# A change to a kernel

A Trainium2 kernel in raw Bass. Each change is traced through the code before it is run; then its result is given, and at the end why.

## The inputs

From the reference program:

~~~python
kernel_name = 'mk_recurrent_d1_jaxref_r8_bbd420'
_drawn_inputs = setup_inputs
def setup_inputs(seed: int=0):
    np.random.seed(seed)
    _w = jnp.asarray
    def _L0_attn_setup():
        import jax, jax.numpy as jnp
        import numpy as np
        B, S, E, H, Dh = (2, 256, 128, 16, 64)
        key = jax.random.key(seed)
        ks = jax.random.split(key, 8)
        w = 0.02
        return {'x': jax.random.normal(ks[0], (B, S, E), jnp.float32), 'Wq': jax.random.normal(ks[1], (H, Dh, E), jnp.float32) * w, 'bq': jax.random.normal(ks[2], (H, Dh), jnp.float32) * w, 'Wk': jax.random.normal(ks[3], (H, Dh, E), jnp.float32) * w, 'bk': jax.random.normal(ks[4], (H, Dh), jnp.float32) * w, 'Wv': jax.random.normal(ks[5], (H, Dh, E), jnp.float32) * w, 'bv': jax.random.normal(ks[6], (H, Dh), jnp.float32) * w, 'proj': jax.random.normal(ks[7], (H * Dh, E), jnp.float32) * w}
    _L0_attn_in = _L0_attn_setup()
    def _L0_ffn_setup():
        import jax, jax.numpy as jnp
        import numpy as np
        INT4_QMAX = 7.0
        def simulate_quantize_int4(w):
            scale = jnp.max(jnp.abs(w)) / INT4_QMAX
            q = jnp.clip(jnp.round(w / scale), -8.0, 7.0)
            return q * scale
        key = jax.random.key(seed)
        k_x, k_w, k_bias, k_a, k_b = jax.random.split(key, 5)
        d_in, features, rank = (128, 128, 16)
        x = jax.random.normal(k_x, (4, 1024, d_in), dtype=jnp.float32)
        kernel = jax.random.normal(k_w, (d_in, features), dtype=jnp.float32)
        bias = jax.random.normal(k_bias, (features,), dtype=jnp.float32)
        a = jax.random.normal(k_a, (d_in, rank), dtype=jnp.float32) * (1.0 / np.sqrt(d_in))
        b = jax.random.normal(k_b, (rank, features), dtype=jnp.float32) * 0.01
        return {'x': x, 'kernel': kernel, 'bias': bias, 'a': a, 'b': b}
    _L0_ffn_in = _L0_ffn_setup()
    _d = {'L0_attn_x': _L0_attn_in['x'], 'L0_attn_Wq': _L0_attn_in['Wq'], 'L0_attn_bq': _L0_attn_in['bq'], 'L0_attn_Wk': _L0_attn_in['Wk'], 'L0_attn_bk': _L0_attn_in['bk'], 'L0_attn_Wv': _L0_attn_in['Wv'], 'L0_attn_bv': _L0_attn_in['bv'], 'L0_attn_proj': _L0_attn_in['proj'], 'L0_ffn_kernel': _L0_ffn_in['kernel'], 'L0_ffn_bias': _L0_ffn_in['bias'], 'L0_ffn_a': _L0_ffn_in['a'], 'L0_ffn_b': _L0_ffn_in['b']}
    _x0 = _d['L0_attn_x']
    _d['L0_attn_x'] = jax.random.normal(jax.random.fold_in(jax.random.key(seed), 1), (4, 1024, 128), dtype=_x0.dtype)
    del _x0
    return _d
def setup_inputs(seed=0):
    import zlib
    import numpy as np
    out = dict(_drawn_inputs(seed))
    spreads = {}
    factors = {'L0_attn_Wq': 8.0,
     'L0_attn_bq': 8.0,
     'L0_attn_Wk': 8.0,
     'L0_attn_bk': 8.0,
     'L0_attn_Wv': 4.568,
     'L0_attn_bv': 4.16,
     'L0_attn_proj': 3.116,
     'L0_ffn_kernel': 3.774,
     'L0_ffn_bias': 8.0,
     'L0_ffn_a': 8.0,
     'L0_ffn_b': 8.0}
    for name, (base, spread) in spreads.items():
        noise = np.random.default_rng([zlib.crc32(name.encode()), seed]).standard_normal(out[name].shape)
        drawn = base * np.exp(spread * noise) if base else spread * noise
        out[name] = jnp.asarray(drawn.astype(out[name].dtype))
    for name, factor in factors.items():
        out[name] = (out[name] * factor).astype(out[name].dtype)
    return out
~~~

## The kernel

This version passes the check below.

~~~python
import math
import concourse.bass as bass
from concourse import mybir
from contextlib import ExitStack
F32 = mybir.dt.float32
F32R = mybir.dt.float32r
F16 = mybir.dt.float16
BF16 = mybir.dt.bfloat16
ALU = mybir.AluOpType
ACT = mybir.ActivationFunctionType
AX = mybir.AxisListType
P = 128
B, S, E = 4, 1024, 128
H, D = 16, 64
HP = H // 2
T = S // P
HALF = 4 * P
R = 16
EPS = 1e-5
SCALE = float(D) ** 0.5
QMAX, QMIN = 7.0, -8.0
ROUND = 1.5 * 2.0 ** 23
LOW = -3.0e38
PIECES = [[(0, 0, 4)], [(1, 1, 3), (3, 3, 1)], [(2, 2, 2)],
          [(0, 4, 4)], [(1, 4, 4)], [(2, 4, 4)], [(3, 4, 4)], [(4, 4, 4)], [(5, 5, 3), (7, 7, 1)], [(6, 6, 2)]]
NPC = len(PIECES)
FIRST_OF, LAST_OF = {0: 0, 1: 3}, {0: 2, 1: 9}
MASKED = [k for k in range(NPC) if any(j == s for j, s, _ in PIECES[k])]
MAXES = [(i, 0, P * (i + 1), True) for i in range(4)]
for _i in range(4, T):
    MAXES += [(_i, 0, HALF, False), (_i, HALF, P * (_i - 3), True)]
NMX = len(MAXES)
SPLIT_LAG = 1
LAG = 4
SLOTS = 4
PART_SLOTS = 5
SPLIT_ON_DVE = ()
GAIN = 32.0
UNITS = B * HP
BODY = range(1, 1 + B)
LOOPS = (UNITS - 1) // B
REST = range(1 + B * LOOPS, UNITS)
SILU_AT = (14, 15, 17)
QK_AT = (0, 3, 5, 7)
def unit_items(u):
    items = []
    for k in range(2 * NPC):
        items.append(("score", u, k))
        if u + 1 < UNITS and k >= 8:
            items.append(("max", u + 1, 2 * (k - 8)))
        for kind, lag in (("split", SPLIT_LAG), ("pv", LAG)):
            if k >= lag:
                items.append((kind, u, k - lag))
            elif u:
                items.append((kind, u - 1, 2 * NPC + k - lag))
        if k == 1:
            items.append(("maxT", u, 1))
        if k == 4 and u:
            items.append(("zT", u - 1, 1))
        if k == 6 and u:
            items.append(("proj", u - 1, 0))
        if u == 0:
            items += FIRST_UNIT.get(k, [])
        if k == 12:
            items.append(("gate", u, 0))
        if k in SILU_AT:
            items.append(("silu", u, SILU_AT.index(k)))
        if k == 19:
            items.append(("gateT", u, 0))
        if k == 18:
            items.append(("zT", u, 0))
        if u + 1 < UNITS:
            if k in QK_AT:
                items.append(("qk", u + 1, QK_AT.index(k)))
            if k in (8, 9):
                items.append(("v", u + 1, k - 8))
            if k in (10, 11):
                items.append(("v2", u + 1, k - 10))
            if k in (12, 13):
                items.append(("v3", u + 1, k - 12))
            if k >= 8:
                items.append(("max", u + 1, 2 * (k - 8) + 1))
            if k == 16:
                items.append(("maxT", u + 1, 0))
        if u % B == 2 and u + 2 < UNITS and k in (9, 11):
            items.append(("w", u + 2, (k - 9) // 2))
    return items
PRE = [("stats", 0, 0), ("w", 0, 0), ("w", 0, 1), ("norm", 0, 0), ("stats", 0, 1), ("xT", 0, 0), ("xT", 0, 1)]
PRE += [("qk", 0, n) for n in range(4)] + [("v", 0, 0), ("v", 0, 1), ("v2", 0, 0), ("v2", 0, 1), ("v3", 0, 0), ("v3", 0, 1)]
PRE += [("max", 0, n) for n in range(NMX)] + [("maxT", 0, 0)]
PRE += [("norm", 0, 1), ("xT", 0, 2), ("xT", 0, 3)] + [("max", 0, n) for n in range(NMX, 2 * NMX)]
FIRST_UNIT = {2: [("stats", 0, 2)], 3: [("norm", 0, 2)], 5: [("xT", 0, 4)], 7: [("xT", 0, 5)],
              8: [("stats", 0, 3), ("gk", 0, 0)], 9: [("norm", 0, 3), ("gk", 0, 1)], 10: [("gk", 0, 2), ("xT", 0, 6)],
              11: [("gk", 0, 3), ("xT", 0, 7)]}
TAIL = [("split", UNITS - 1, 2 * NPC - n) for n in range(SPLIT_LAG, 0, -1)]
TAIL += [("pv", UNITS - 1, 2 * NPC - n) for n in range(LAG, 0, -1)]
TAIL += [("zT", UNITS - 1, 1), ("proj", UNITS - 1, 0)]
TURN_KINDS = ("qk", "v", "maxT", "zT", "proj", "w", "gate", "gateT", "xT", "gk")
TURNS = [x for x in PRE + [y for u in range(UNITS) for y in unit_items(u)] + TAIL if x[0] in TURN_KINDS]
LOOP_TURN = TURNS.index(next(x for x in unit_items(1) if x[0] in TURN_KINDS))
PERIOD = sum(x[0] in TURN_KINDS for u in BODY for x in unit_items(u))
assert PERIOD % 2 == 0
PER_PAIR = ("w",)
def attention_kernel(nc, x, Wq, bq, Wk, bk, Wv, bv, proj, kern, bias, lora_a, lora_b, out):
    x_t = x.rearrange("b (t p) e -> p (b t) e", p=P)
    w_rows = [w.rearrange("h d e -> (h d) e") for w in (Wq, Wk, Wv)]
    b_cols = [w.rearrange("h d -> d h") for w in (bq, bk)]
    bv_row = bv.rearrange("h d -> (h d)").rearrange("(a n) -> a n", a=1)
    ctx = ExitStack()
    with ctx:
        def sb(name, shape, dt=F32):
            return ctx.enter_context(nc.sbuf_tensor(name, shape, dt))
        x_sb = sb("x_sb", [P, B * T, E])
        xn = sb("xn", [P, B * T, E])
        gate_sb = sb("gate_sb", [P, E])
        out_sb = sb("out_sb", [P, 2, E])
        xT_hi = sb("xT_hi", [P, B * S], F32R)
        xT_lo = sb("xT_lo", [P, B * S], F32R)
        w_nat = sb("w_nat", [P, 3, E])
        wT_hi = sb("wT_hi", [P, 3 * P], F32R)
        wT_lo = sb("wT_lo", [P, 3 * P], F32R)
        b_all = sb("b_all", [D, 2, H])
        b_act = sb("b_act", [D, 2, 2])
        b_dve = sb("b_dve", [D, 2, 2])
        bv_all = sb("bv_all", [P, H * D])
        bv_cur = sb("bv_cur", [P, P])
        pj = sb("pj", [P, HP * E])
        QA = sb("QA", [P, 2, 2, S], F32R)
        KA = sb("KA", [P, 2, 2, S], F32R)
        QB = sb("QB", [D + 1, 2, 2, S], F32R)
        KB = sb("KB", [D + 1, 2, 2, S], F32R)
        V1 = sb("V1", [P, 2, T, 2, D + 1], BF16)
        V23 = sb("V23", [P, 2, 2, T, 2, D], BF16)
        v_sb = sb("v_sb", [P, 2, HALF])
        v_rest = sb("v_rest", [P, 2, HALF])
        probs = sb("probs", [P, SLOTS, HALF])
        p_hi = sb("p_hi", [P, PART_SLOTS, HALF], F16)
        p_lo = sb("p_lo", [P, PART_SLOTS, HALF], F16)
        z = sb("z", [P, 4, 2, P])
        zT = sb("zT", [P, 8, 2, D])
        mx = sb("mx", [P, 2, 12])
        neg_max = sb("neg_max", [T, 2, P], F32R)
        rden = sb("rden", [P, 2, 4])
        causal = sb("causal", [P, HALF])
        ident = sb("ident", [P, P])
        gw_hi = sb("gw_hi", [P, P], F32R)
        gw_lo = sb("gw_lo", [P, P], F32R)
        g_bias = sb("g_bias", [P, 1])[:, :]
        g_exp = sb("g_exp", [P, P])
        g_den = sb("g_den", [P, P])
        gT = sb("gT", [P, P])
        stats = sb("stats", [P, B * T, 6])
        mv = sb("mv", [P, B * T, 2])
        kw = sb("kw", [P, P])[:, :]
        kw_q = sb("kw_q", [P, P])[:, :]
        kw_sum = sb("kw_sum", [P, P])[:, :]
        la = sb("la", [P, R])[:, :]
        laT = sb("laT", [R, P])[:, :]
        lb = sb("lb", [R, P])[:, :]
        kmax = sb("kmax", [P, 8])[:, :]
        minus_half = sb("minus_half", [P, T])[:, :]
        ones_row = sb("ones_row", [1, P])[:, :]
        kmax_row = sb("kmax_row", [1, 8])[:, :]
        bank = [ctx.enter_context(nc.psum_tensor(f"bank{i}", [P, HALF], F32)) for i in range(8)]
        score_ps, max_ps, z_ps, turn_ps = bank[0:2], bank[2:4], bank[4:6], bank[6:8]
        count = {}
        def sem(name, per, span=1, weight=1, lead=0):
            count[name] = (ctx.enter_context(nc.semaphore(name)), per, span, weight, lead)
            return name
        scores_ready = sem("scores_ready", 2 * NPC)
        probs_used = sem("probs_used", 2 * NPC)
        maxes_ready = sem("maxes_ready", 2 * NMX)
        turns = dict(qk=4, v=2, maxT=2, zT=2, proj=1, w=2, gate=1, gateT=1, xT=2 * B, gk=4)
        turn_ready = {k: sem(f"{k}_ready", n, span=B if k in PER_PAIR else 1) for k, n in turns.items()}
        probs_ready = sem("probs_ready", 2 * NPC)
        p_hi_ready = sem("p_hi_ready", 2 * NPC)
        v1_ready = sem("v1_ready", 2)
        v2_ready = sem("v2_ready", 2)
        hi_ready = sem("hi_ready", 4 * 2)
        zT_copied = sem("zT_copied", 2)
        w_hi_ready = sem("w_hi_ready", 2, span=B)
        xT_hi_ready = sem("xT_hi_ready", 2 * B)
        g_abs_ready = sem("g_abs_ready", 1)
        g_exp_ready = sem("g_exp_ready", 1)
        gate_stored = sem("gate_stored", 1)
        lo_ready = sem("lo_ready", 4)
        v_stored = sem("v_stored", 2)
        v_rest_ready = sem("v_rest_ready", 2)
        v3_ready = sem("v3_ready", 2)
        maxes_used = sem("maxes_used", 2 * NMX)
        mx_ready = sem("mx_ready", 2)
        neg_max_ready = sem("neg_max_ready", 2)
        rden_ready = sem("rden_ready", 4)
        z_stored = sem("z_stored", 4)
        gated = sem("gated", 1, lead=1)
        out_ready = sem("out_ready", 1)
        w_lo_ready = sem("w_lo_ready", 2, span=B)
        xT_lo_ready = sem("xT_lo_ready", 2 * B)
        gk_used = sem("gk_used", 4)
        g_steps = sem("g_steps", 5)
        gT_ready = sem("gT_ready", 1)
        masked_ready = sem("masked_ready", 2 * len(MASKED))
        p_lo_ready = sem("p_lo_ready", 2 * NPC)
        qA_filled = sem("qA_filled", 1, weight=16)
        kB_filled = sem("kB_filled", 1, weight=16)
        max_row = [sem(f"max_row{h}", 1, weight=16) for h in range(2)]
        w_loaded = sem("w_loaded", 3, span=B, weight=16)
        out_written = [sem(f"out_written{par}", 1, span=2, weight=16, lead=1) for par in range(2)]
        def by_head(ap):
            return ap.rearrange("p (t h d) -> p t h d", t=4, h=2)
        def inc(ins, name):
            ins.then_inc(count[name][0], count[name][3])
        def wait(eng, name, hp, u, n):
            s, per, span, weight, lead = count[name]
            fixed = (u // span * per + n + lead) * weight
            if isinstance(hp, int):
                assert hp == 0
                if fixed > 0:
                    eng.wait_ge(s, fixed)
            else:
                assert fixed > 0, (name, u, n)
                eng.wait_ge(s, hp * (B // span * per * weight) + fixed)
        def freed(turn):
            kind, u, n = turn
            name = {"qk": lo_ready, "v": v_stored, "maxT": neg_max_ready, "zT": zT_copied, "proj": gated,
                    "w": w_lo_ready, "gate": g_steps, "gateT": gate_stored, "xT": xT_lo_ready, "gk": gk_used}[kind]
            return name, u, n + 1
        def turn_bank(turn):
            return turn_ps[(TURNS.index(turn) - LOOP_TURN) % 2]
        def run(eng, item):
            for x in PRE + unit_items(0):
                item(0, *x)
            with eng.Fori(0, LOOPS) as hp:
                for u in BODY:
                    for x in unit_items(u):
                        item(hp, *x)
            for u in REST:
                for x in unit_items(u):
                    item(0, *x)
            for x in TAIL:
                item(0, *x)
        s_x = [ctx.enter_context(nc.semaphore(f"x_loaded{b}")) for b in range(B)]
        names = ("consts_loaded", "pj_loaded", "gw_loaded", "ident_zero", "ident_ready", "causal_ready", "ones_ready", "pow_ready", "var_eps_done",
                 "fixed_ready", "stats_done", "mv_done", "rstd_done", "xn_done",
                 "kmax_ready", "kmax_row_ready", "gw_step", "gw_ready", "max_seen", "probs_seen",)
        s = {n: ctx.enter_context(nc.semaphore(n)) for n in names}
        block = ctx.enter_context(nc.Block())
        @block.sync
        def _(sp):
            sp.dma_start(x_sb[:, 0:T, :], x_t[:, 0:T, :]).then_inc(s_x[0], 16)
            sp.dma_start(b_all[:, 0, :], b_cols[0], allow_slow_non_contiguous=True).then_inc(s["consts_loaded"], 16)
            sp.dma_start(b_all[:, 1, :], b_cols[1], allow_slow_non_contiguous=True).then_inc(s["consts_loaded"], 16)
            sp.dma_start(bv_all[:, :], bv_row.partition_broadcast(P)).then_inc(s["consts_loaded"], 16)
            for b in range(1, B):
                sp.dma_start(x_sb[:, b * T:(b + 1) * T, :], x_t[:, b * T:(b + 1) * T, :]).then_inc(s_x[b], 16)
            sp.dma_start(pj[:, :].rearrange("p (c e) -> p c e", e=E), proj.rearrange("(c p) e -> p c e", p=P)).then_inc(s["pj_loaded"], 16)
            def item(hp, kind, u, n):
                par = u % 2
                if (kind, n) == ("qk", 1):
                    wait(sp, hi_ready, hp, u, 4)
                    inc(sp.dma_start(QA[D:P, par, :, :].bitcast(F32), QA[0:D, par, :, :].bitcast(F32)), qA_filled)
                elif (kind, n) == ("qk", 3):
                    wait(sp, hi_ready, hp, u, 8)
                    inc(sp.dma_start(KB[0:D, par, :, :].bitcast(F32), KA[0:D, par, :, :].bitcast(F32)), kB_filled)
                elif kind == "maxT":
                    wait(sp, neg_max_ready, hp, u, n + 1)
                    inc(sp.dma_start(QB[D:D + 1, par, n, :].bitcast(F32), neg_max[:, n, :].bitcast(F32)), max_row[n])
                elif kind == "proj":
                    wait(sp, out_ready, hp, u, 1)
                    inc(sp.dma_start(out[u % B, bass.ds((hp + u // B) * P, P), :], out_sb[:, par, :]), out_written[par])
            for name in out_written:
                sp.sem_inc(count[name][0], 16)
            run(sp, item)
            for name in out_written:
                wait(sp, name, 0, UNITS, 0)
        @block.gpsimd
        def _(pool):
            def load_pair(pair):
                for i, w in enumerate(w_rows):
                    inc(pool.dma_start(w_nat[:, i, :], w[bass.ds(pair * P, P), :]), w_loaded)
            load_pair(0)
            pool.dma_start(kw, kern).then_inc(s["gw_loaded"], 16)
            pool.dma_start(la, lora_a).then_inc(s["gw_loaded"], 16)
            pool.dma_start(lb, lora_b).then_inc(s["gw_loaded"], 16)
            pool.dma_start(g_bias, bias.rearrange("(p a) -> p a", a=1)).then_inc(s["gw_loaded"], 16)
            pool.memset(minus_half, -0.5).then_inc(s["pow_ready"], 1)
            pool.memset(ident[:, :], 0.0).then_inc(s["ident_zero"], 1)
            pool.memset(causal[:, :], 0.0).then_inc(s["ident_zero"], 1)
            pool.wait_ge(s["ident_zero"], 2)
            pool.affine_select(out=ident[:, :], in_=ident[:, :], compare_op=ALU.not_equal, fill=1.0, base=0,
                               pattern=[[-1, P]], channel_multiplier=1).then_inc(s["ident_ready"], 1)
            pool.affine_select(out=causal[:, HALF - P:HALF], in_=causal[:, HALF - P:HALF], compare_op=ALU.is_ge,
                               fill=LOW, base=0, pattern=[[-1, P]], channel_multiplier=1).then_inc(s["causal_ready"], 1)
            pool.memset(ones_row, 1.0).then_inc(s["ones_ready"], 1)
            for par in range(2):
                pool.memset(V1[:, par, :, :, D:D + 1], SCALE).then_inc(s["fixed_ready"], 1)
            pool.wait_ge(s["pow_ready"], 1)
            def item(hp, kind, u, n):
                if kind == "w" and n == 1:
                    wait(pool, turn_ready["w"], hp, u, 2)
                    load_pair((hp + u // B + 1) % HP)
                elif kind == "split" and n not in SPLIT_ON_DVE:
                    cols = P * sum(w for _, _, w in PIECES[n % NPC])
                    wait(pool, p_hi_ready, hp, u, n + 1)
                    inc(pool.tensor_tensor(out=p_lo[:, n % PART_SLOTS, 0:cols], in0=probs[:, n % SLOTS, 0:cols],
                                           in1=p_hi[:, n % PART_SLOTS, 0:cols], op=ALU.subtract), p_lo_ready)
                elif kind == "stats":
                    var = mv[:, n * T:(n + 1) * T, 1]
                    pool.wait_ge(s["var_eps_done"], n + 1)
                    pool.tensor_tensor(out=var, in0=var, in1=minus_half, op=ALU.pow).then_inc(s["rstd_done"], 1)
                elif kind == "score" and n % NPC in MASKED:
                    segments = PIECES[n % NPC]
                    slot = probs[:, n % SLOTS, :].rearrange("p (t n) -> p t n", n=P)
                    diag = slot[:, 0::3, :] if len(segments) == 2 else slot[:, 0:1, :]
                    wait(pool, probs_ready, hp, u, n + 1)
                    pool.sem_inc(s["probs_seen"], 1)
                    inc(pool.affine_select(out=diag, in_=diag, compare_op=ALU.is_ge, fill=0.0, base=0,
                                           pattern=[[0, len(segments)], [1, P]], channel_multiplier=-1), masked_ready)
            run(pool, item)
            wait(pool, w_loaded, 0, UNITS, 3)
        @block.scalar
        def _(act):
            act.wait_ge(s["consts_loaded"], 48)
            def item(hp, kind, u, n):
                turn, par = (kind, u, n), u % 2
                if kind == "score":
                    wait(act, scores_ready, hp, u, n + 1)
                    wait(act, p_lo_ready, hp, u, n + 1 - SLOTS)
                    cols = P * sum(w for _, _, w in PIECES[n % NPC])
                    inc(nc.scalar.activation(probs[:, n % SLOTS, 0:cols], score_ps[n % 2][:, 0:cols], ACT.Exp,
                                             scale=1.0 / SCALE), probs_ready)
                elif kind == "split":
                    if n % NPC in MASKED:
                        wait(act, masked_ready, hp, u, n // NPC * len(MASKED) + MASKED.index(n % NPC) + 1)
                    else:
                        wait(act, probs_ready, hp, u, n + 1)
                    wait(act, probs_used, hp, u, n + 1 - PART_SLOTS)
                    cols = P * sum(w for _, _, w in PIECES[n % NPC])
                    inc(nc.scalar.activation(p_hi[:, n % PART_SLOTS, 0:cols], probs[:, n % SLOTS, 0:cols], ACT.Copy),
                        p_hi_ready)
                elif kind in ("v2", "v3"):
                    part, src, name, made = {"v2": (V1[:, par, :, :, 0:D], v_sb, v_stored, v1_ready),
                                             "v3": (V23[:, 0, par, :, :, :], v_rest, v_rest_ready, v2_ready)}[kind]
                    wait(act, name, hp, u, n + 1)
                    inc(nc.scalar.activation(part[:, 4 * n:4 * n + 4], by_head(src[:, n, :]), ACT.Copy), made)
                elif kind == "qk":
                    which, half = n // 2, n % 2
                    wait(act, turn_ready[kind], hp, u, n + 1)
                    if u % B == 0 and n == 0:
                        wait(act, w_hi_ready, hp, u, 2)
                    for h in range(2):
                        dst = (QA, KA)[which][0:D, par, h, half * HALF:(half + 1) * HALF]
                        inc(nc.scalar.activation(dst, turn_bank(turn)[h * D:(h + 1) * D, :], ACT.Identity,
                                                 bias=b_act[:, which, h:h + 1]), hi_ready)
                elif kind == "zT":
                    wait(act, turn_ready[kind], hp, u, n + 1)
                    if n == 0:
                        wait(act, turn_ready["proj"], hp, u, 0)
                    for tp in range(2):
                        row = (2 * n + tp) * 16
                        src = turn_bank(turn)[:, tp * 2 * P:(tp + 1) * 2 * P].rearrange("p (h a c) -> p c h a", h=2, c=8)
                        ins = nc.scalar.copy(zT[:, :, :, row:row + 16], src)
                    inc(ins, zT_copied)
                elif kind == "w":
                    wait(act, turn_ready[kind], hp, u, n + 1)
                    cols = slice(0, 2 * P) if n == 0 else slice(2 * P, 3 * P)
                    if n == 0:
                        wait(act, hi_ready, hp, u, 0)
                        nc.scalar.copy(b_act[:, :, :], b_all[:, :, bass.ds((hp + u // B) * 2, 2)])
                    inc(nc.scalar.activation(wT_hi[:, cols], turn_bank(turn)[:, 0:cols.stop - cols.start], ACT.Copy),
                        w_hi_ready)
                elif kind == "xT":
                    wait(act, turn_ready[kind], hp, u, n + 1)
                    inc(nc.scalar.activation(xT_hi[:, n * HALF:(n + 1) * HALF], turn_bank(turn)[:, :], ACT.Copy),
                        xT_hi_ready)
                elif kind == "gate":
                    wait(act, turn_ready[kind], hp, u, 1)
                    if u == 0:
                        act.wait_ge(s["gw_loaded"], 64)
                    wait(act, gT_ready, hp, u, 0)
                    inc(nc.scalar.activation(g_exp[:, :], turn_bank(turn)[:, 0:P], ACT.Abs, bias=g_bias), g_abs_ready)
                    wait(act, g_abs_ready, hp, u, 1)
                    inc(nc.scalar.activation(g_exp[:, :], g_exp[:, :], ACT.Exp, scale=-1.0), g_exp_ready)
                elif kind == "gateT":
                    wait(act, turn_ready[kind], hp, u, 1)
                    wait(act, gated, hp, u, 0)
                    inc(nc.scalar.copy(gate_sb[:, :], turn_bank(turn)[:, 0:E]),
                        gate_stored)
            run(act, item)
        @block.vector
        def _(dve):
            dve.sem_inc(count[gated][0], 1)
            for par in range(2):
                nc.vector.memset(KB[D:D + 1, par, :, :].bitcast(F32), 1.0).then_inc(s["fixed_ready"], 1)
            dve.wait_ge(s["causal_ready"], 1)
            step = [0]
            def then(ins):
                step[0] += 1
                ins.then_inc(s["gw_step"], 1)
                dve.wait_ge(s["gw_step"], step[0])
            def gk_part(n, ps):
                if n == 0:
                    inc(nc.vector.reduce_max(kmax_row[0:1, 0:1], ps[0:1, 0:P], AX.X), gk_used)
                elif n == 1:
                    inc(nc.vector.tensor_copy(laT, ps[0:R, 0:P]), gk_used)
                elif n == 2:
                    inc(nc.vector.tensor_scalar(kmax[:, 1:2], ps[:, 0:1], 1.0 / QMAX, None, ALU.mult), gk_used)
                    wait(dve, gk_used, 0, 0, 3)
                    then(nc.vector.reciprocal(kmax[:, 2:3], kmax[:, 1:2]))
                    then(nc.vector.tensor_scalar(kw_q, kw, kmax[:, 2:3], None, ALU.mult))
                    then(nc.vector.tensor_scalar(kw_q, kw_q, ROUND, -ROUND, ALU.add, ALU.add))
                    then(nc.vector.tensor_scalar(kw_q, kw_q, QMIN, QMAX, ALU.max, ALU.min))
                else:
                    inc(nc.vector.scalar_tensor_tensor(out=kw_sum, in0=kw_q, scalar=kmax[:, 1:2], in1=ps[:, 0:P],
                                                       op0=ALU.mult, op1=ALU.add), gk_used)
                    wait(dve, gk_used, 0, 0, 4)
                    then(nc.vector.tensor_copy(gw_hi[:, :], kw_sum))
                    nc.vector.tensor_tensor(out=gw_lo[:, :], in0=kw_sum, in1=gw_hi[:, :].bitcast(F32), op=ALU.subtract
                                            ).then_inc(s["gw_ready"], 1)
            def row_max(hp, u, n):
                h, (i, _, keys, diagonal) = n // NMX, MAXES[n % NMX]
                col = i if diagonal else T + i - 4
                ps = max_ps[n % 2][:, 0:keys]
                if n % NMX == 0:
                    wait(dve, turn_ready["maxT"], hp, u, h + 1 - 2)
                wait(dve, maxes_ready, hp, u, n + 1)
                if diagonal:
                    dve.sem_inc(s["max_seen"], 1)
                    ins = nc.vector.tensor_tensor_reduce(out=ps, in0=ps, in1=causal[:, HALF - keys:HALF], scale=1.0,
                                                         scalar=LOW, op0=ALU.add, op1=ALU.max,
                                                         accum_out=mx[:, h, col:col + 1])
                else:
                    ins = nc.vector.reduce_max(mx[:, h, col:col + 1], ps, AX.X)
                inc(ins, maxes_used)
                if n % NMX == NMX - 1:
                    wait(dve, maxes_used, hp, u, n + 1)
                    inc(nc.vector.tensor_tensor(out=mx[:, h, 4:8], in0=mx[:, h, 4:8], in1=mx[:, h, 8:12], op=ALU.max),
                        mx_ready)
            def store_z(hp, u, h, half):
                ps = z_ps[half][:, 0:4 * (D + 1)].rearrange("p (t c) -> p t c", t=4)
                n = h * 2 + half + 1
                wait(dve, probs_used, hp, u, h * NPC + LAST_OF[half] + 1)
                inc(nc.vector.reciprocal(rden[:, half, :], ps[:, :, D]), rden_ready)
                if h == 0:
                    wait(dve, turn_ready["zT"], hp, u, half + 1 - 2)
                wait(dve, rden_ready, hp, u, n)
                for tp in range(2):
                    ins = nc.vector.tensor_tensor(
                        out=z[:, 2 * half + tp, h, :].rearrange("p (c d) -> p c d", c=2),
                        in0=ps[:, 2 * tp:2 * tp + 2, 0:D],
                        in1=rden[:, half, 2 * tp:2 * tp + 2].unsqueeze(2).to_broadcast([P, 2, D]), op=ALU.mult)
                inc(ins, z_stored)
            def item(hp, kind, u, n):
                turn, par = (kind, u, n), u % 2
                if kind == "stats":
                    dve.wait_ge(s_x[n], 16)
                    for t in range(n * T, (n + 1) * T):
                        nc.vector.bn_stats(stats[:, t, :], x_sb[:, t, :]).then_inc(s["stats_done"], 1)
                    for t in range(n * T, (n + 1) * T):
                        dve.wait_ge(s["stats_done"], t + 1)
                        nc.vector.bn_aggr(mv[:, t, :], stats[:, t, :]).then_inc(s["mv_done"], 1)
                    dve.wait_ge(s["mv_done"], (n + 1) * T)
                    nc.vector.tensor_scalar(mv[:, n * T:(n + 1) * T, 1], mv[:, n * T:(n + 1) * T, 1], EPS, None,
                                            ALU.add).then_inc(s["var_eps_done"], 1)
                    if n == B - 1:
                        dve.wait_ge(s["gw_loaded"], 64)
                        nc.vector.tensor_reduce(kmax[:, 0:1], kw, AX.X, ALU.max, apply_absolute_value=True
                                                ).then_inc(s["kmax_ready"], 1)
                elif kind == "norm":
                    dve.wait_ge(s["rstd_done"], n + 1)
                    for t in range(n * T, (n + 1) * T):
                        nc.vector.tensor_scalar(xn[:, t, :], x_sb[:, t, :], mv[:, t, 0:1], mv[:, t, 1:2],
                                                ALU.subtract, ALU.mult).then_inc(s["xn_done"], 1)
                elif kind == "xT":
                    cols = slice(n * HALF, (n + 1) * HALF)
                    wait(dve, xT_hi_ready, hp, u, n + 1)
                    inc(nc.vector.tensor_tensor(out=xT_lo[:, cols], in0=turn_bank(turn)[:, :],
                                                in1=xT_hi[:, cols].bitcast(F32), op=ALU.subtract), xT_lo_ready)
                elif kind == "gk":
                    wait(dve, turn_ready[kind], hp, u, n + 1)
                    gk_part(n, turn_bank(turn))
                elif kind == "pv" and n % NPC in (LAST_OF[0], LAST_OF[1]):
                    store_z(hp, u, n // NPC, int(n % NPC == LAST_OF[1]))
                elif kind == "max":
                    row_max(hp, u, n)
                elif kind == "qk":
                    which, half = n // 2, n % 2
                    cols = slice(half * HALF, (half + 1) * HALF)
                    wait(dve, hi_ready, hp, u, 2 * (n + 1))
                    if u % B == 0 and n == 0:
                        wait(dve, w_lo_ready, hp, u, 2)
                    for h in range(2):
                        hi = (QA, KA)[which][0:D, par, h, cols]
                        lo = (QB[0:D, par, h, cols], KA[D:P, par, h, cols])[which]
                        ins = nc.vector.scalar_tensor_tensor(out=lo, in0=turn_bank(turn)[h * D:(h + 1) * D, :],
                                                             scalar=b_dve[:, which, h:h + 1], in1=hi.bitcast(F32),
                                                             op0=ALU.add, op1=ALU.subtract)
                    inc(ins, lo_ready)
                elif kind == "v":
                    wait(dve, turn_ready[kind], hp, u, n + 1)
                    wait(dve, v1_ready, hp, u, n + 1 - 2)
                    inc(nc.vector.tensor_tensor(
                        out=v_sb[:, n, :].rearrange("p (t c) -> p t c", t=4),
                        in0=turn_bank(turn)[:, :].rearrange("p (t c) -> p t c", t=4),
                        in1=bv_cur[:, :].unsqueeze(1).to_broadcast([P, 4, P]), op=ALU.add), v_stored)
                elif kind == "v2":
                    wait(dve, v1_ready, hp, u, n + 1)
                    inc(nc.vector.tensor_tensor(out=by_head(v_rest[:, n, :]), in0=by_head(v_sb[:, n, :]),
                                                in1=V1[:, par, 4 * n:4 * n + 4, :, 0:D], op=ALU.subtract),
                        v_rest_ready)
                elif kind == "v3":
                    wait(dve, v2_ready, hp, u, n + 1)
                    inc(nc.vector.tensor_tensor(out=V23[:, 1, par, 4 * n:4 * n + 4, :, :],
                                                in0=by_head(v_rest[:, n, :]),
                                                in1=V23[:, 0, par, 4 * n:4 * n + 4, :, :], op=ALU.subtract), v3_ready)
                elif kind == "split" and n in SPLIT_ON_DVE:
                    cols = P * sum(w for _, _, w in PIECES[n % NPC])
                    wait(dve, p_hi_ready, hp, u, n + 1)
                    wait(dve, p_lo_ready, hp, u, n)
                    inc(nc.vector.tensor_tensor(out=p_lo[:, n % PART_SLOTS, 0:cols], in0=probs[:, n % SLOTS, 0:cols],
                                                in1=p_hi[:, n % PART_SLOTS, 0:cols], op=ALU.subtract), p_lo_ready)
                elif kind == "maxT":
                    wait(dve, turn_ready[kind], hp, u, n + 1)
                    wait(dve, max_row[n], hp, u, 0)
                    inc(nc.vector.tensor_scalar(neg_max[:, n, :], turn_bank(turn)[0:T, 0:P], -1.0, SCALE * math.log(GAIN),
                                                ALU.mult, ALU.add), neg_max_ready)
                elif kind == "proj":
                    wait(dve, turn_ready[kind], hp, u, 1)
                    wait(dve, gate_stored, hp, u, 1)
                    wait(dve, out_written[par], hp, u, 0)
                    inc(nc.vector.tensor_tensor(out=out_sb[:, par, :], in0=turn_bank(turn)[:, 0:E],
                                                in1=gate_sb[:, :], op=ALU.mult), gated)
                    wait(dve, gated, hp, u, 1)
                    inc(nc.vector.tensor_tensor(out=out_sb[:, par, :], in0=out_sb[:, par, :],
                                                in1=x_sb[:, bass.ds(u % B * T + hp + u // B, 1), :], op=ALU.add),
                        out_ready)
                elif kind == "w":
                    cols = slice(0, 2 * P) if n == 0 else slice(2 * P, 3 * P)
                    pair = hp + u // B
                    if n == 0:
                        wait(dve, v_stored, hp, u - 1, 2)
                        nc.vector.tensor_copy(b_dve[:, :, :], b_all[:, :, bass.ds(pair * 2, 2)])
                        nc.vector.tensor_copy(bv_cur[:, :], bv_all[:, bass.ds(pair * P, P)])
                    wait(dve, w_hi_ready, hp, u, n + 1)
                    inc(nc.vector.tensor_tensor(out=wT_lo[:, cols], in0=turn_bank(turn)[:, 0:cols.stop - cols.start],
                                                in1=wT_hi[:, cols].bitcast(F32), op=ALU.subtract), w_lo_ready)
                elif kind == "gate":
                    wait(dve, g_abs_ready, hp, u, 1)
                    wait(dve, turn_ready["gateT"], hp, u, 0)
                    inc(nc.vector.tensor_scalar(gT[:, :], turn_bank(turn)[:, 0:P], g_bias, None, ALU.add), g_steps)
                elif kind == "silu":
                    if n == 0:
                        wait(dve, g_exp_ready, hp, u, 1)
                        inc(nc.vector.tensor_scalar(g_den[:, :], g_exp[:, :], 1.0, None, ALU.add), g_steps)
                        wait(dve, g_steps, hp, u, 2)
                        inc(nc.vector.scalar_tensor_tensor(out=g_exp[:, :], in0=gT[:, :], scalar=0.0, in1=g_exp[:, :],
                                                           op0=ALU.is_ge, op1=ALU.max), g_steps)
                    elif n == 1:
                        inc(nc.vector.reciprocal(g_den[:, :], g_den[:, :]), g_steps)
                    else:
                        wait(dve, g_steps, hp, u, 4)
                        inc(nc.vector.tensor_tensor(out=gT[:, :], in0=gT[:, :], in1=g_exp[:, :], op=ALU.mult), g_steps)
                        wait(dve, g_steps, hp, u, 5)
                        inc(nc.vector.tensor_tensor(out=gT[:, :], in0=gT[:, :], in1=g_den[:, :], op=ALU.mult),
                            gT_ready)
            dve.wait_ge(s["consts_loaded"], 48)
            run(dve, item)
        @block.tensor
        def _(pe):
            mm = nc.tensor.matmul
            pe.wait_ge(s["ident_ready"], 1)
            def three(out, w_hi, w_lo, m_hi, m_lo, **kw):
                mm(out, w_hi, m_hi, start=True, stop=False, **kw)
                mm(out, w_hi, m_lo, start=False, stop=False, **kw)
                return mm(out, w_lo, m_hi, start=False, stop=True, **kw)
            def item(hp, kind, u, n):
                turn, b, par = (kind, u, n), u % B, u % 2
                if kind == "score":
                    h, k = n // NPC, n % NPC
                    ps = score_ps[n % 2]
                    if k == 0:
                        wait(pe, max_row[h], hp, u, 1)
                        if h == 0:
                            wait(pe, kB_filled, hp, u, 1)
                        if u == 0 and h == 0:
                            pe.wait_ge(s["fixed_ready"], 4)
                    wait(pe, probs_ready, hp, u, n + 1 - 2)
                    at = 0
                    for j, s0, w in PIECES[k]:
                        keys, queries = slice(j * P, (j + 1) * P), slice(s0 * P, (s0 + w) * P)
                        dst = ps[:, at:at + w * P]
                        mm(dst, KA[:, par, h, keys], QA[:, par, h, queries], start=True, stop=False)
                        last = mm(dst, KB[:, par, h, keys], QB[:, par, h, queries], start=False, stop=True)
                        at += w * P
                    inc(last, scores_ready)
                elif kind == "pv":
                    h, k = n // NPC, n % NPC
                    half = int(k >= FIRST_OF[1])
                    first = k == FIRST_OF[half]
                    if n == 0:
                        wait(pe, v3_ready, hp, u, 2)
                    if first:
                        wait(pe, z_stored, hp, u, h * 2 + half + 1 - 2)
                    wait(pe, p_lo_ready, hp, u, n + 1)
                    at = 0
                    for j, s0, w in PIECES[k]:
                        i = s0
                        while i < s0 + w:
                            alone = i % 2
                            width = (1 if alone else 2) * P
                            for odd in range(2):
                                c = (i // 2 % 2 * 2 + odd) * (D + 1)
                                dst = z_ps[half][D if alone else 0:P, c:c + D + 1]
                                cols = slice(at + odd, at + width, 2)
                                hi, lo = p_hi[:, n % PART_SLOTS, cols], p_lo[:, n % PART_SLOTS, cols]
                                products = [(hi, V1[:, par, j, h, :])]
                                products += [(hi, V23[:, part, par, j, h, :]) for part in range(2)]
                                products += [(lo, V1[:, par, j, h, :]), (lo, V23[:, 0, par, j, h, :])]
                                for x, (p, v) in enumerate(products):
                                    last = mm(dst if v.shape[-1] == D + 1 else dst[:, 0:D], p, v, start=first,
                                              stop=x == len(products) - 1 and (j == i or j == i + 1),
                                              skip_group_check=True)
                                    first = False
                            at += width
                            i += 1 if alone else 2
                    inc(last, probs_used)
                elif kind == "max":
                    h, (i, key0, keys, _) = n // NMX, MAXES[n % NMX]
                    if n in (0, 4):
                        wait(pe, lo_ready, hp, u, 4 if n else 3)
                    if n == 0:
                        wait(pe, qA_filled, hp, u, 1)
                    wait(pe, maxes_used, hp, u, n + 1 - 2)
                    inc(mm(max_ps[n % 2][:, 0:keys], QA[:, par, h, i * P:(i + 1) * P],
                           KA[:, par, h, key0:key0 + keys], start=True, stop=True), maxes_ready)
                elif kind in TURN_KINDS:
                    if TURNS.index(turn) >= 2:
                        name, before, at = freed(TURNS[TURNS.index(turn) - 2])
                        wait(pe, name, hp, before, at)
                    ps = turn_bank(turn)
                    if kind == "qk":
                        which, half = n // 2, n % 2
                        if b == 0 and n == 0:
                            wait(pe, w_lo_ready, hp, u, 2)
                        if u == 0:
                            wait(pe, xT_lo_ready, 0, 0, n % 2 + 1)
                        if u == 1 and n == 0:
                            pe.wait_ge(count[xT_lo_ready][0], 2 * 2)
                        col0 = b * S + half * HALF
                        w = slice(which * P, (which + 1) * P)
                        last = three(ps[:, :], wT_hi[:, w], wT_lo[:, w], xT_hi[:, col0:col0 + HALF],
                                     xT_lo[:, col0:col0 + HALF])
                    elif kind == "v":
                        for i in range(4):
                            tok = b * S + (4 * n + i) * P
                            last = three(ps[:, i * P:(i + 1) * P], xT_hi[:, tok:tok + P], xT_lo[:, tok:tok + P],
                                         wT_hi[:, 2 * P:3 * P], wT_lo[:, 2 * P:3 * P])
                    elif kind == "maxT":
                        wait(pe, mx_ready, hp, u, n + 1)
                        last = nc.tensor.transpose(ps[0:T, 0:P], mx[:, n, 0:T], ident[:, :])
                    elif kind == "zT":
                        wait(pe, z_stored, hp, u, 2 + n + 1)
                        for tp in range(2):
                            for h in range(2):
                                c = (tp * 2 + h) * P
                                last = nc.tensor.transpose(ps[:, c:c + P], z[:, 2 * n + tp, h, :], ident[:, :])
                    elif kind == "proj":
                        wait(pe, zT_copied, hp, u, 2)
                        if u == 0:
                            pe.wait_ge(s["pj_loaded"], 16)
                        for c in range(8):
                            last = mm(ps[:, 0:E], zT[:, c, :, :].rearrange("p h a -> p (h a)"),
                                      pj[:, c * E:(c + 1) * E], start=c == 0, stop=c == 7)
                    elif kind == "w":
                        if n == 0:
                            wait(pe, w_loaded, hp, u, 3)
                        for i in (0, 1) if n == 0 else (2,):
                            c = (i % 2) * P
                            last = nc.tensor.transpose(ps[:, c:c + P], w_nat[:, i, :], ident[:, :])
                    elif kind == "gate":
                        if u == 0:
                            pe.wait_ge(s["gw_ready"], 1)
                        rows = bass.ds((hp + u // B) * P + b * S, P)
                        last = three(ps[:, 0:P], gw_hi[:, :], gw_lo[:, :], xT_hi[:, rows], xT_lo[:, rows])
                    elif kind == "gateT":
                        wait(pe, gT_ready, hp, u, 1)
                        last = nc.tensor.transpose(ps[:, 0:P], gT[:, :], ident[:, :])
                    elif kind == "xT":
                        pe.wait_ge(s["xn_done"], (n + 1) * 4)
                        for i in range(4):
                            last = nc.tensor.transpose(ps[:, i * P:(i + 1) * P], xn[:, n * 4 + i, :], ident[:, :])
                    elif kind == "gk":
                        if n == 0:
                            pe.wait_ge(s["kmax_ready"], 1)
                            last = nc.tensor.transpose(ps[0:1, 0:P], kmax[:, 0:1], ident[:, :])
                        elif n == 1:
                            last = nc.tensor.transpose(ps[0:R, 0:P], la, ident[:, :])
                        elif n == 2:
                            wait(pe, gk_used, 0, 0, 1)
                            pe.wait_ge(s["ones_ready"], 1)
                            last = mm(ps[:, 0:1], ones_row, kmax_row[0:1, 0:1], start=True, stop=True)
                        else:
                            wait(pe, gk_used, 0, 0, 2)
                            last = mm(ps[:, 0:P], laT, lb, start=True, stop=True)
                    inc(last, turn_ready[kind])
            run(pe, item)
_INS = ["L0_attn_x", "L0_attn_Wq", "L0_attn_bq", "L0_attn_Wk", "L0_attn_bk", "L0_attn_Wv", "L0_attn_bv",
        "L0_attn_proj", "L0_ffn_kernel", "L0_ffn_bias", "L0_ffn_a", "L0_ffn_b"]
def kernel(**inputs):
    import numpy as _np
    import concourse.bacc as _bacc
    from concourse import mybir as _mybir
    from concourse.bass_utils import run_bass_kernel_spmd as _run
    nc = _bacc.Bacc("TRN2", target_bir_lowering=False, num_devices=1)
    arrays, args = {}, []
    for name in _INS:
        a = _np.ascontiguousarray(inputs[name])
        arrays[f"in_{name}_dram"] = a
        args.append(nc.dram_tensor(f"in_{name}_dram", a.shape, _mybir.dt.from_np(a.dtype), kind="ExternalInput").ap())
    args.append(nc.dram_tensor("out_dram", (B, S, E), _mybir.dt.float32, kind="ExternalOutput").ap())
    attention_kernel(nc, *args)
    r = _run(nc, [arrays], core_ids=[0])
    return r.results[0]["out_dram"]
~~~

## The check

Each version is built for the chip and then run in the instruction-level simulator with its race detector on. The run must end, and the outputs must be finite and agree with the reference within bounds. A version can fail by a data race, a semaphore race, a deadlock, NaN or inf, wrong values, a read of memory that it has not written, or a refusal by the build. The simulator fills memory that was never written with NaN and refuses most reads of bytes that still belong to an earlier tile.

## Change 1, to the kernel above

~~~diff
--- before.py
+++ after.py
@@ -40,50 +40,40 @@
 BODY = range(1, 1 + B)
 LOOPS = (UNITS - 1) // B
 REST = range(1 + B * LOOPS, UNITS)
-SILU_AT = (14, 15, 17)
-QK_AT = (0, 3, 5, 7)
+QK_AT = (0, 2, 5, 7)
+V_AT = {"v": (8, 10), "v2": (10, 12), "v3": (12, 14)}
+MAX_AT = [8 + n * 15 // (2 * NMX) for n in range(2 * NMX)]
+MAXT_AT = (16, 24)
+W_AT = (11, 13)
+GATE_AT, SILU_AT, GATET_AT = 12, (15, 16, 18), 19
+ZT_AT = (18, 25)
+PROJ_AT = 27
+SLOTS_A_UNIT = 2 * NPC
 def unit_items(u):
     items = []
-    for k in range(2 * NPC):
+    for k in range(SLOTS_A_UNIT):
+        def due(slots, this, last):
+            return [(this if slot < SLOTS_A_UNIT else last, n) for n, slot in enumerate(slots)
+                    if slot % SLOTS_A_UNIT == k and 0 <= (this if slot < SLOTS_A_UNIT else last) < UNITS]
+        maxes = due(MAX_AT, u + 1, u) if u else [x for x in due(MAX_AT, u + 1, u) if x[0]]
         items.append(("score", u, k))
-        if u + 1 < UNITS and k >= 8:
-            items.append(("max", u + 1, 2 * (k - 8)))
+        items += [("max", *x) for x in maxes[:1]]
         for kind, lag in (("split", SPLIT_LAG), ("pv", LAG)):
-            if k >= lag:
-                items.append((kind, u, k - lag))
-            elif u:
-                items.append((kind, u - 1, 2 * NPC + k - lag))
-        if k == 1:
-            items.append(("maxT", u, 1))
-        if k == 4 and u:
-            items.append(("zT", u - 1, 1))
-        if k == 6 and u:
-            items.append(("proj", u - 1, 0))
+            items += [(kind, *x) for x in [(u, k - lag) if k >= lag else (u - 1, SLOTS_A_UNIT + k - lag)] if x[0] >= 0]
+        items += [("maxT", *x) for x in due(MAXT_AT, u + 1, u)]
+        items += [("zT", *x) for x in due(ZT_AT, u, u - 1)]
+        items += [("proj", *x) for x in due((PROJ_AT,), u, u - 1)]
         if u == 0:
             items += FIRST_UNIT.get(k, [])
-        if k == 12:
-            items.append(("gate", u, 0))
-        if k in SILU_AT:
-            items.append(("silu", u, SILU_AT.index(k)))
-        if k == 19:
-            items.append(("gateT", u, 0))
-        if k == 18:
-            items.append(("zT", u, 0))
-        if u + 1 < UNITS:
-            if k in QK_AT:
-                items.append(("qk", u + 1, QK_AT.index(k)))
-            if k in (8, 9):
-                items.append(("v", u + 1, k - 8))
-            if k in (10, 11):
-                items.append(("v2", u + 1, k - 10))
-            if k in (12, 13):
-                items.append(("v3", u + 1, k - 12))
-            if k >= 8:
-                items.append(("max", u + 1, 2 * (k - 8) + 1))
-            if k == 16:
-                items.append(("maxT", u + 1, 0))
-        if u % B == 2 and u + 2 < UNITS and k in (9, 11):
-            items.append(("w", u + 2, (k - 9) // 2))
+        items += [("gate", *x) for x in due((GATE_AT,), u, u)]
+        items += [("silu", *x) for x in due(SILU_AT, u, u)]
+        items += [("gateT", *x) for x in due((GATET_AT,), u, u)]
+        items += [("qk", *x) for x in due(QK_AT, u + 1, u)]
+        for kind, at in V_AT.items():
+            items += [(kind, *x) for x in due(at, u + 1, u)]
+        items += [("max", *x) for x in maxes[1:]]
+        if u % B == 2 and u + 2 < UNITS:
+            items += [("w", *x) for x in due(W_AT, u + 2, u)]
     return items
 PRE = [("stats", 0, 0), ("w", 0, 0), ("w", 0, 1), ("norm", 0, 0), ("stats", 0, 1), ("xT", 0, 0), ("xT", 0, 1)]
 PRE += [("qk", 0, n) for n in range(4)] + [("v", 0, 0), ("v", 0, 1), ("v2", 0, 0), ("v2", 0, 1), ("v3", 0, 0), ("v3", 0, 1)]
~~~

### Trace

1. The diff, in order.
 - The schedule constants become slot lists. `QK_AT` is (0,2,5,7), v/v2/v3 move to (8,10)/(10,12)/(12,14), and maxes spread over slots 8 to 22. `MAXT_AT` is (16,24), `W_AT` (11,13), `SILU_AT` (15,16,18), `ZT_AT` (18,25), `PROJ_AT` 27.
 - `unit_items` is rebuilt around `due`. This touches item order on all engines, the turn banks 6 and 7, the max banks 2 and 3, `mx`, `neg_max`, `z`, `zT`, `V1`, `V23`, `wT_*` and `b_*`.
 - No instruction, shape, semaphore or buffer changes.

2. Does `due` yield every item once? `MAX_AT` is 8,8,9,9,10,11,11,12,13,13,14,14,15,16,16,17,18,18,19,19,20,21,21,22. So n=0..19 of u+1 fall in k=8..19, and n=20..23 fall in the next unit: k=0 (20), k=1 (21,22), k=2 (23). No slot holds more than two, and `maxes[:1]` then `maxes[1:]` keep n ascending. For u=0, `if x[0]` drops unit 0's late maxes, which PRE already issues, and keeps unit 1's. For u=31, n<20 would name unit 32 and is dropped, while (31,20..23) stay. zT slot 25 gives (u-1,1) at k=5 and proj slot 27 gives u-1 at k=7; -1 is filtered. maxT slot 24 gives (u,1) at k=4, including (0,1), and PRE holds (0,0). TAIL supplies zT(31,1) and proj(31). Complete, with no duplicates.

3. Do bank parity and the loop still agree? The turns of a unit are k0 qk0, k2 qk1, k4 maxT1, k5 zT(u-1,1) and qk2, k7 proj(u-1) and qk3, k8 v0, k10 v1, k12 gate, k16 maxT(u+1,0), k18 zT(u,0), k19 gateT: 13 in all. Four units plus two w turns make 54, which is even. The first body turn is qk(2,0), whose two predecessors are zT(0,0) and gateT(0,0). At hp=1 the real predecessors are zT(4,0) and gateT(4,0). `wait(pe, zT_copied, 1, 0, 1)` gives 8+1=9, exactly 4*2+1. Gate_stored gives 4+1=5, also exact. REST starts 7*54 turns later, so parity holds.

4. Could a loop wait trip `assert fixed > 0`? Body items now include max(1,20..23): fixed is 24+n+1 for maxes_ready and 24+n-1 for maxes_used. The unit-0 items in the body are zT(0,1), proj(0) and the late split/pv. zT(0,1) uses z_stored 4 and turn_ready 2. proj(0) uses zT_copied 2, gate_stored 1 and out_written (0+0+1)*16=16. All are positive.

5. Are maxes ready before maxT, and is `mx` free? max n=11 is at slot 14 and maxT(u+1,0) at 16; n=23 is at k=2 and maxT(u,1) at k=4. Overwriting `mx[:,0]` at k=8 waits maxT count 2(u+1)-1=2u+1, which is maxT(u,0) from the previous unit. `mx[:,1]` at n=12, k=15, waits 2u+2, met by k=4. Both targets are earlier in the list, so no cycle.

6. Is QA/KA overwritten while late maxes read it? At k=0..2 of u, max(u,20..23) reads parity u%2, while qk(u+1,*) writes the other. The next write to parity u%2 is qk(u+2,0), whose act step waits for a PE turn after those matmuls. The Trainium skill states that matmuls complete in program order. Scores of u-1 are covered likewise. This closes.

7. Does score find its max row? score(u,0) needs max_row[0], started by maxT(u,0) at k=16 of u-1. score(u,10) needs max_row[1], started at k=4 of u. The row DMA waits for neg_max_ready, and reuse of neg_max waits for max_row at 16u. On sync, qk(u+1,1) at k=2 now precedes maxT(u,1); it waits only hi_ready from PE/ACT work at k=2, which does not need that later DMA.

8. Does max n=0 at k=8 have its operands? It waits lo_ready 3 and qA_filled, and n=4 at k=10 waits lo_ready 4. qk3 is at k=7, so the producers come first. Banks 2 and 3 alternate through maxes_used n-1, and 24 per unit keeps parity.

9. z and zT. pv(u-1,19) runs at k=3 and stores the fourth z; zT(u-1,1) is at k=5. pv(u,12) at k=16 stores the third, and zT(u,0) at k=18 needs three. Rewriting z half 0 at k=6 needs zT count 2u-1 (previous k=18), and half 1 at k=13 needs 2u (k=5). ACT's zT(u,0) waits proj count u, met at k=7. proj(u-1) at k=7 needs both copies, met at k=5. gateT(u) waits gated u+1, which is the initial 1 plus u projections, also met by k=7.

10. V chain. In slot 10, v1 comes before v2(0); in slot 12, v2(1) before v3(0); v3(1) is at 14. `v_sb` reuse waits v1_ready of the former unit. `V1` of parity u+1 is last read by pv(u-1) ending at k=3, ahead of the PE v turn at k=8, and ACT waits v_stored. pv(u+1,0) needs v3_ready 2, made at k=14. No slot is read early.

11. Weights, the closest new ordering. v(3,1) moved to k=10, and w(4,0) moved to k=11. DVE's overwrite of `bv_cur` waits `v_stored` at 3*2+2=8, made at k=10. ACT's `b_act` copy waits hi_ready 32, complete at k=7. `wT_hi` is overwritten only after the w transpose, behind v(3,1) on PE; V columns wait until k=13. Pool's reload waits turn_ready w count 2 at that same k=13, and needs no later item to get there.

12. Gate. gT is rewritten at k=12 after gateT(u-1), and g_exp after gT_ready u. silu at 15,16,18 keeps g_steps order 2,3,4,5, and gateT at 19 follows. In unit 0, gk3 at k=11 precedes gate at 12, and v(1,1) at k=10 sits behind gk2 and xT6 with its own freed wait.

13. Unit 0 input coverage: qk(1,0) waits xT_lo 4, made in PRE. qk(2,*) in unit 1 reads xT 4,5, and the two-back turn waits in unit 0 have already passed xT7's xT_lo 8. Reads are of written data.

14. Forecast. Every wait traced points at an earlier item or the same item's producer, and counts match across the loop seam. The riskiest new access is the w(4,0) rewrite of `bv_cur`/`wT` one slot after v(3,1), closed by `wait(dve, v_stored, hp, u - 1, 2)` and PE order. A pass is expected.

Verdict before the run: it passes the check (chance of passing: 95 in 100).

### Result

The version passed the check.

## Why change 1 passed

A near version deadlocked:

~~~text
DeadlockException: Deadlock detected!
simulate(): machine quiescent with 8 timeline(s) still parked — deadlock:
  Core 0: DVE waits for an instruction of its own.
  The program has branches, so an instruction said to be still to come may never run.
  Core 0: DVE is stuck at I-10072 (FusedRegOps, just before kernel.py:532): v_stored (Sem125) is 7 and must be >= 8. DVE I-3200 (TensorTensor, kernel.py:492) adds 1 on each pass of its loop, and DVE is stuck in that loop at I-10072; 11 more instructions would add to it.
[cut]
~~~

From that version to this one:

~~~diff
--- before.py
+++ after.py
@@ -45,5 +45,5 @@
 MAX_AT = [8 + n * 15 // (2 * NMX) for n in range(2 * NMX)]
 MAXT_AT = (16, 24)
-W_AT = (9, 11)
+W_AT = (11, 13)
 GATE_AT, SILU_AT, GATET_AT = 12, (15, 16, 18), 19
 ZT_AT = (18, 25)
~~~

The tightest new ordering is `w(4,0)` against `v(3,1)`. DVE's `w` item with n == 0 first runs `wait(dve, v_stored, hp, u - 1, 2)`, because it then overwrites `bv_cur`, which `v(3,1)` still reads. For u=4 at hp=0 the target is 3*2+2 = 8. The eighth increment comes from `v(3,1)`, an instruction of DVE itself.

The rule comes from the code and the message: an in-order engine cannot wait for an increment that its own later instruction makes. `V_AT = {"v": (8, 10), ...}` puts `v(3,1)` at k=10 of unit 2, and `W_AT = (11, 13)` puts `w(4,0)` at k=11, so DVE has made the increment before it waits.

The near version has `W_AT = (9, 11)`. There `w(4,0)` is issued at k=9, when v_stored is 7. The message shows this: "DVE waits for an instruction of its own", v_stored "is 7 and must be >= 8", with the adding `TensorTensor` in the same loop. The kernel before the change also had w at 9 and 11, but v at 8 and 9, and the v item was appended before the w item within k=9. Moving the second v to 10 requires w to move too.

The trace in hindsight. The forecast was right, and step 11 decided it: it found the `v_stored` target of 8 and its producer at k=10, ahead of w at k=11. One detail there is false: "Pool's reload waits turn_ready w count 2". For `w(4,1)` at hp=0 the target is 4//4*2+2 = 4; 2 is only the argument n. The conclusion stands, since PE's fourth w turn is that same item at k=13. The recounted figures of steps 2, 3, 4, 5 and 9 hold: 24 maxes, 13 turns a unit, 54 a period, and the seam values 9 and 5. The pass settles the doubts about the loop seam and the asserts for this schedule. It settles nothing about the chip.

To carry over. When a software-pipelined schedule moves items between slots, check for each moved item every wait whose increment the same engine makes, and confirm that the producing item is still issued earlier, order within a slot included.
